# A change to a kernel

A Trainium2 kernel in raw Bass. Each change is traced through the code before it is run; then its result is given, and at the end why.

## The inputs

From the reference program:

~~~python
kernel_name = 'mk_gps_d2_gnn_r32_9100d7'
~~~

The reference program's inputs, by name, type and shape:

~~~text
x: float32 [3125, 256]
src: int32 [50000]
dst: int32 [50000]
L0_gnn_Wv: float32 [256, 256]
L0_gnn_bv: float32 [256]
L0_gnn_wq: float32 [256]
L0_gnn_bq: float32 []
L0_gnn_wk: float32 [256]
L0_gnn_bk: float32 []
L0_mix_Wqkv: float32 [768, 256]
L0_mix_ln1_g: float32 [256]
L0_mix_ln1_b: float32 [256]
L0_mix_W1: float32 [256, 256]
L0_mix_b1: float32 [256]
L0_mix_W2: float32 [256, 256]
L0_mix_b2: float32 [256]
L0_mix_ln2_g: float32 [256]
L0_mix_ln2_b: float32 [256]
L0_ffn_Wr: float32 [256, 8]
L0_ffn_br: float32 [8]
L0_ffn_ln_g: float32 [8, 256]
L0_ffn_ln_b: float32 [8, 256]
L0_ffn_W1: float32 [8, 256, 1024]
L0_ffn_b1: float32 [8, 1024]
L0_ffn_W2: float32 [8, 1024, 256]
L0_ffn_b2: float32 [8, 256]
L1_gnn_W_src: float32 [256, 256]
L1_gnn_b_src: float32 [256]
L1_gnn_W_dst: float32 [256, 256]
L1_gnn_b_dst: float32 [256]
L1_gnn_attn: float32 [256]
L1_mix_kln_weight: float32 [8, 1, 32]
L1_mix_kln_bias: float32 [8, 1, 32]
L1_mix_vln_weight: float32 [8, 1, 32]
L1_mix_vln_bias: float32 [8, 1, 32]
L1_ffn_sW1: float32 [256, 256]
L1_ffn_sb1: float32 [256]
L1_ffn_sW2: float32 [256, 128]
L1_ffn_sb2: float32 [128]
L1_ffn_sW3: float32 [128, 256]
L1_ffn_sb3: float32 [256]
L1_ffn_eW1: float32 [4, 256, 128]
L1_ffn_eb1: float32 [4, 128]
L1_ffn_eW2: float32 [4, 128, 64]
L1_ffn_eb2: float32 [4, 64]
L1_ffn_eW3: float32 [4, 64, 256]
L1_ffn_eb3: float32 [4, 256]
L1_ffn_gW: float32 [256, 4]
L1_ffn_gb: float32 [4]
~~~

## The kernel

This version passes the check below. Parts that the changes do not touch are left out, as marked.

~~~python
import concourse.bass as bass
from concourse import mybir
from contextlib import ExitStack
F32 = mybir.dt.float32
I32 = mybir.dt.int32
U32 = mybir.dt.uint32
ALU = mybir.AluOpType
ACT = mybir.ActivationFunctionType
AX = mybir.AxisListType
P = 128
NODES, D = 3125, 256
NODE_TILES = -(-NODES // P)
# ... lines 13 to 19 left out
GROUP = 5
GROUPS = 84
STEPS = GROUP * GROUPS
HEADS, HD = 8, 32
E0, HID = 8, 1024
SLOT_TILES = 56
# ... lines 26 to 29 left out
class Own:
    def __init__(self, eng, sem):
        self.eng, self.sem = eng, sem
# ... lines 33 to 38 left out
    def wait(self):
        if self.i is None:
            self.eng.wait_ge(self.sem, self.total)
        else:
            self.eng.wait_ge(self.sem, self.i * self.per + (self.total - self.first * self.per))
    def loop(self, i, per, first=0):
        self.i, self.per, self.first, self.at = i, per, first, self.total
    def end(self, last):
        assert self.total - self.at == self.per, (self.total - self.at, self.per)
        self.total += (last - self.first - 1) * self.per
# ... lines 49 to 61 left out
    def sb(self, name, shape, dt=F32):
        return self.ctx.enter_context(self.nc.sbuf_tensor(f"{self.tag}_{name}", shape, dt))
# ... lines 64 to 89 left out
def prepare_edges(nc, S, A):
    with Phase(nc, "prepare_edges") as ph:
# ... lines 92 to 99 left out
        step_row = ph.sb("step_row", [P, STEPS])
        step_col = ph.sb("step_col", [GROUPS, GROUP])
        reached = ph.sb("reached", [EDGE_ROWS, EDGE_CHUNKS, STEPS])
        pick = ph.sb("pick", [EDGE_ROWS, EDGE_CHUNKS, STEPS])
        blk = ph.sb("block_of_step", [P, STEPS])
        blkT = ph.sb("block_of_step_col", [GROUPS, GROUP])
        relR = ph.sb("rel_rows_sb", [GROUPS, GROUP, P])
        keyR = ph.sb("key_rows_sb", [GROUPS, GROUP, P])
        tmpR = ph.sb("tmp_rows", [GROUPS, GROUP, P])
        edge = ph.sb("key_ends", [1, 2])
        keyS = ph.sb("key_scan", [GROUPS, 3, GROUP * P])
        zero = ph.sb("zeros", [P, D])
        loaded, made, own_s, got, rows_out, ends_out, keys_in, zs = (ph.sem(n) for n in (
            "edge_loads", "pool_made", "dve_own", "pe_done", "rows_out", "ends_out", "keys_in", "zero_out"))
        block = ph.block()
        @block.vector
        def _(dve):
# ... lines 117 to 137 left out
            own(v.tensor_copy(S.srcX[:, :], S.ps[:, 0, 0:STEPS]))
            own(v.scalar_tensor_tensor(blk[:, :], step_row[:, :], 1.0, S.ps[:, 2, 0:STEPS], ALU.add, ALU.subtract))
            own(v.scalar_tensor_tensor(blkT[:, :], step_col[:, :], 1.0, S.ps[0:GROUPS, 5, 0:GROUP], ALU.add,
# ... lines 141 to 146 left out
            own(v.scalar_tensor_tensor(S.relX[:, :], blk[:, :], -float(P), S.ps[:, 1, 0:STEPS], ALU.mult, ALU.add))
            for k in range(GROUP):
                src = S.ps[0:GROUPS, 3 + k // 4, (k % 4) * P:(k % 4 + 1) * P]
# ... lines 150 to 153 left out
            own(v.tensor_scalar(S.validX[:, :], S.relX[:, :], 0.0, None, ALU.is_ge))
            own(v.tensor_scalar(keyR[:, :, :], relR[:, :, :], 0.0, None, ALU.is_ge))
            own.wait()
            own(v.scalar_tensor_tensor(S.validX[:, :], S.relX[:, :], float(P - 1), S.validX[:, :], ALU.is_le, ALU.mult))
# ... lines 158 to 174 left out
        def _(sp):
# ... lines 176 to 180 left out
            sp.dma_start(S.rel_dram.rearrange("(k p) e -> p k e", p=GROUPS), relR[:, :, :]).then_inc(rows_out, 16)
            key_rows = S.key_dram[1:1 + STEPS * P].rearrange("(k p e) -> p k e", p=GROUPS, e=P)
# ... lines 183 to 185 left out
            sp.dma_start(S.key_dram[1 + STEPS * P:2 + STEPS * P].rearrange("(a b) -> a b", a=1),
# ... lines 187 to 189 left out
            for o in range(3):
                sp.dma_start(keyS[:, o, :], S.key_dram[o:o + STEPS * P].rearrange("(p e) -> p e", p=GROUPS)
# ... lines 192 to 198 left out
        def _(pool):
# ... lines 200 to 204 left out
            g.iota(S.iota_row[:, :], [[1, P]], base=0, channel_multiplier=0, allow_small_or_imprecise_dtypes=True)
            g.iota(S.iota_col[:, :], [[0, 1]], base=0, channel_multiplier=1, allow_small_or_imprecise_dtypes=True)
            g.iota(step_row[:, :], [[1, STEPS]], base=0, channel_multiplier=0, allow_small_or_imprecise_dtypes=True)
            g.iota(step_col[:, :], [[GROUPS, GROUP]], base=0, channel_multiplier=1,
# ... lines 209 to 215 left out
        def _(pe):
            t = nc.tensor
            pe.wait_ge(own_s, S.picked)
            for c in range(EDGE_CHUNKS):
                st, sp = c == 0, c == EDGE_CHUNKS - 1
                t.matmul(S.ps[:, 0, 0:STEPS], srcF[:, c, :], pick[:, c, :], start=st, stop=sp)
                t.matmul(S.ps[:, 1, 0:STEPS], dstF[:, c, :], pick[:, c, :], start=st, stop=sp)
                t.matmul(S.ps[:, 2, 0:STEPS], S.ones[0:EDGE_ROWS, :], reached[:, c, :], start=st, stop=sp)
            for k in range(GROUP):
                for c in range(EDGE_CHUNKS):
                    st, sp = c == 0, c == EDGE_CHUNKS - 1
                    t.matmul(S.ps[0:GROUPS, 3 + k // 4, (k % 4) * P:(k % 4 + 1) * P],
                             pick[:, c, k * GROUPS:(k + 1) * GROUPS], dstF[:, c, :], start=st, stop=sp)
                for c in range(EDGE_CHUNKS):
                    st, sp = c == 0, c == EDGE_CHUNKS - 1
                    last = t.matmul(S.ps[0:GROUPS, 5, k:k + 1], reached[:, c, k * GROUPS:(k + 1) * GROUPS],
                                    S.ones[0:EDGE_ROWS, 0:1], start=st, stop=sp)
            last.then_inc(got, 1)
RING = 5
def tiles(eng):
    with eng.Fori(0, T5) as i:
        for j in range(RING):
            yield i, i * RING + j, j, i * RING + (j + 1)
def after(eng, sem, n):
    eng.wait_ge(sem, n + RING)
def again(eng, sem, n):
    eng.wait_ge(sem, n)
def bank_again(eng, sem, j, n):
    eng.wait_ge(sem, n + RING - (1 if j == 0 else 2))
# ... lines 245 to 256 left out
def copy_transposed(nc, ph, act, j, n, bank, xT, name="xT"):
# ... lines 258 to 260 left out
def transpose_tile(nc, ph, pe, src, j, bank, ident, name="xT"):
    for c in range(2):
        last = nc.tensor.transpose(ph.ps[:, bank, c * P:(c + 1) * P], src[:, j, c * P:(c + 1) * P], ident[:, :])
    last.then_inc(ph[name + "_psum"], 1)
def project_layer0(nc, S, A):
    with Phase(nc, "project_layer0") as ph:
        ph.ps = S.ps
# ... lines 268 to 288 left out
        def _(sp):
# ... lines 290 to 295 left out
            with sp.Fori(0, T5) as i:
# ... lines 297 to 301 left out
        def _(pool):
            g, made = nc.gpsimd, ph["pool_made"]
# ... lines 304 to 316 left out
        def _(dve):
# ... lines 318 to 334 left out
                v.scalar_tensor_tensor(kf[:, j, :], S.ps[:, kv_bank(j), 0:D], 0.0, neg[:, j, 1, :], ALU.max,
                                       ALU.add).then_inc(ph["k_feature"], 1)
                after(dve, ph["h_biased"], n)
                for m in range(2):
                    ins = v.tensor_tensor_reduce(out=prod[:, j, m, :], in0=hrow[:, j, 0:D], in1=wqk[:, m, :],
                                                 scale=1.0, scalar=0.0, op0=ALU.mult, op1=ALU.add,
                                                 accum_out=qk5[:, m, j:j + 1])
                ins.then_inc(ph["qk_dots"], 1)
                if j == RING - 1:
                    after(dve, ph["qk_dots"], n)
                    v.tensor_copy(S.qk[:, :, bass.ds(i * RING, RING)], qk5[:, :, :])
                    v.tensor_scalar(hrow[:, :, D], qk5[:, 0, :], bqk[:, 0:1], None, ALU.add
                                    ).then_inc(ph["h_done"], 1)
            dve.wait_ge(ph["h_done"], T5)
            own(v.tensor_scalar(S.qk[:, 1, :], S.qk[:, 1, :], bqk[:, 1:2], None, ALU.add))
            after(dve, ph["kv_used"], NODE_TILES)
            dve.wait_ge(ph["pool_made"], 5)
            own(v.tensor_copy(kvs[:, :, :], S.ps[:, 6:8, 0:P + 1]))
            own.wait()
            for c in range(2):
                own(v.tensor_tensor(S.kvbd[:, c, 0:P], kvs[:, c, 0:P], S.head_blocks[:, :], ALU.mult))
                own(v.tensor_scalar(S.kvbd[:, c, P:P + 4], mask4[:, :], kvs[:, c, P:P + 1], None, ALU.mult))
            own.wait()
        @block.scalar
        def _(act):
            a = nc.scalar
            act.wait_ge(ph["eps_done"], 1)
            a.activation(rstd[:, :], rstd[:, :], ACT.Sqrt).then_inc(ph["sqrt_done"], 1)
            for name in ("xT_ready", "q_neg", "q_exp", "k_neg", "k_exp", "v_feature"):
                act.sem_inc(ph[name], RING)
            act.wait_ge(ph["pool_made"], 1)
            for i, t, j, n in tiles(act):
                again(act, ph["kv_psum"], n)
                copy_transposed(nc, ph, act, j, n, 4 + j % 2, xT)
                for m, (psum, neg_s, exp_s, used, bank, off) in enumerate((
                        ("hq_psum", "q_neg", "q_exp", "q_feature", hq_bank(j), D),
                        ("kv_psum", "k_neg", "k_exp", "k_feature", kv_bank(j), 0))):
                    after(act, ph[psum], n)
                    again(act, ph[used], n)
                    a.activation(neg[:, j, m, :], S.ps[:, bank, off:off + D], ACT.Relu, scale=-1.0
                                 ).then_inc(ph[neg_s], 1)
                    if m == 1:
                        again(act, ph["kv_used"], n)
                        a.activation(vf[:, j, :, 0:P], S.ps[:, bank, D:2 * D].rearrange("p (c n) -> p c n", c=2),
                                     ACT.Copy).then_inc(ph["v_feature"], 1)
                        after(act, ph["v_feature"], n)
                    after(act, ph[neg_s], n)
                    a.activation(neg[:, j, m, :], neg[:, j, m, :], ACT.Exp, scale=-1.0).then_inc(ph[exp_s], 1)
        @block.tensor
        def _(pe):
            t_ = nc.tensor
            pe.wait_ge(ph["weights_in"], 32)
            for name in ("xT_psum", "hq_psum", "kv_psum", "kv_used"):
                pe.sem_inc(ph[name], RING)
            def products(j, n):
                after(pe, ph["xn_ready"], n)
                bank_again(pe, ph["xT_ready"], j, n)
                transpose_tile(nc, ph, pe, xn, j, 4 + j % 2, S.ident)
                after(pe, ph["xT_ready"], n)
                for half, (psum, bank) in enumerate((("hq_psum", hq_bank(j)), ("kv_psum", kv_bank(j)))):
                    for used in (("h_biased", "q_feature") if half == 0 else ("k_feature", "v_feature")):
                        bank_again(pe, ph[used], j, n)
                    for c in range(2):
                        ins = t_.matmul(S.ps[:, bank, :], xT[:, j, c, :], W[:, c, half * 512:(half + 1) * 512],
                                        start=c == 0, stop=c == 1)
                    ins.then_inc(ph[psum], 1)
            def group(i, first, last):
                for j in range(RING):
                    products(j, i * RING + (j + 1))
                for j in range(RING):
                    after(pe, ph["k_feature"], i * RING + (j + 1))
                    after(pe, ph["v_feature"], i * RING + (j + 1))
                    rows = LAST_ROWS if last and j == RING - 1 else P
                    for c in range(2):
                        ins = t_.matmul(S.ps[:, 6 + c, 0:P + 1], kf[0:rows, j, c * P:(c + 1) * P],
                                        vf[0:rows, j, c, :], start=first and j == 0, stop=last and j == RING - 1)
                    ins.then_inc(ph["kv_used"], 1)
            group(0, True, False)
            with pe.Fori(1, T5 - 1) as i:
                group(i, False, False)
# ... lines 415 to 434 stand in the diff
    eng.load(regs, S.blockI[0:1, bass.ds(k, 1), 0:GROUP].squeeze(1))
    return [bass.RuntimeValue.of_register_unchecked(r).with_bounds(min_val=0, max_val=NODE_TILES - 1) for r in regs]
def gather_edges(nc, S, ph, block, table, idx, got, relB, work=None):
    ph.for_gathers(*[f"gathered{h}" for h in range(LANES)])
    @block.gpsimd
    def _(pool):
        def indices(i, h, k, n):
            pool.wait_ge(ph["rows_used"], n)
            nc.gpsimd.tensor_copy(idx[:, h, :], S.srcX[:, bass.ds(k * GROUP, GROUP)]).then_inc(ph["idx_ready"], 1)
        indices(0, 0, 0, 1)
        for i, h, k, n, later in groups_ahead(pool, 1):
            if later:
                indices(*later)
            pool.wait_ge(ph[f"kept{h}"], i * 16 + 16)
            pool.wait_ge(ph["idx_ready"], n)
            pool.sem_inc(ph["gather_gate"], 1)
            for j in range(GROUP):
                nc.gpsimd.indirect_dma_start(got[:, h, j, :], None, table,
                                             bass.IndirectOffsetOnAxis(ap=idx[:, h, j:j + 1], axis=0)
                                             ).then_inc(ph[f"gathered{h}"], 16)
    @block.sync
    def _(sp):
        for i, h, k, n in groups(sp):
            sp.wait_ge(ph["hot_ready"], n)
            sp.dma_start(relB[:, h, :], S.rel_dram[bass.ds(k * GROUP, GROUP), :].rearrange("g e -> (g e)")
                         .partition_broadcast(P)).then_inc(ph[f"rel_in{h}"], 16)
    @block.scalar
    def _(act):
        for h in range(LANES):
            act.sem_inc(ph[f"kept{h}"], 16)
        for i, h, k, n in groups(act):
            act.wait_ge(ph[f"gathered{h}"], i * (16 * GROUP) + 16 * GROUP)
            act.dma_start(S.step_dram[bass.ds(k, 1), :, :].rearrange("a p (g d) -> (a p) g d", d=D),
                          got[:, h, :, 0:D]).then_inc(ph[f"kept{h}"], 16)
            if work:
                work(act, h, n)
        for h in range(LANES):
            act.wait_ge(ph[f"kept{h}"], 16 * BODIES + 16)
def onehot_T(nc, S, ph, dve, hot, relB, i, h, n):
    dve.wait_ge(ph[f"rel_in{h}"], i * 16 + 16)
    dve.wait_ge(ph["dst_psum"], n)
    nc.vector.tensor_scalar(hot[:, h, :], relB[:, h, :], S.iota_col[:, 0:1], None, ALU.is_equal
                            ).then_inc(ph["hot_ready"], 1)
def score_layer0(nc, S, A):
    with Phase(nc, "score_layer0") as ph:
        idx = ph.sb("gather_idx", [P, LANES, GROUP], I32)
        got = ph.sb("h_of_sources", [P, LANES, GROUP, D + 1])
        relB = ph.sb("rel_bcast", [P, LANES, GROUP * P])
        hot = ph.sb("dst_onehot_T", [P, LANES, GROUP * P])
        block = ph.block()
        gather_edges(nc, S, ph, block, S.htab_dram, idx, got, relB)
        @block.vector
        def _(dve):
            for name in ("hot_ready", "rows_used"):
                dve.sem_inc(ph[name], LANES)
            for h in range(AHEAD):
                onehot_T(nc, S, ph, dve, hot, relB, 0, h, h + 1)
            for i, h, k, n, later in groups_ahead(dve, AHEAD):
                if later:
                    onehot_T(nc, S, ph, dve, hot, relB, later[0], later[1], later[3])
                dve.wait_ge(ph[f"gathered{h}"], i * (16 * GROUP) + 16 * GROUP)
                dve.wait_ge(ph["dst_psum"], n + LANES)
                nc.vector.tensor_tensor(S.scoreX[:, bass.ds(k * GROUP, GROUP)], S.ps[:, h, 0:GROUP],
                                        got[:, h, :, D], ALU.add).then_inc(ph["rows_used"], 1)
        @block.tensor
        def _(pe):
            pe.sem_inc(ph["dst_psum"], LANES)
            for i, h, k, n in groups(pe):
                blocks = dst_blocks(pe, S, k)
                pe.wait_ge(ph["hot_ready"], n + LANES)
                pe.wait_ge(ph["rows_used"], n)
                for j, b in enumerate(blocks):
                    last = nc.tensor.matmul(S.ps[:, h, j:j + 1], hot[:, h, j * P:(j + 1) * P],
                                            S.qk[:, 1, bass.ds(b, 1)], start=True, stop=True)
                last.then_inc(ph["dst_psum"], 1)
def softmax_weights(nc, S, A, leaky):
    N = GROUP * P
    with Phase(nc, f"softmax_weights_{S.layer}") as ph:
        score = ph.sb("score_scan", [GROUPS, N])
        fwd = ph.sb("max_forward", [GROUPS, N])
        bwd = ph.sb("max_backward", [GROUPS, N])
        ends = ph.sb("row_ends", [GROUPS, 2])
        rows = ph.sb("row_ends_T", [1, 4, GROUPS])
        carry = ph.sb("carry_rows", [1, 2, GROUPS + 1])
        carryT = ph.sb("carry_cols", [GROUPS, 2])
        ps2 = S.ps[:, :, :].rearrange("p b n -> p (b n)")
        block = ph.block()
        @block.vector
        def _(dve):
            v, own = nc.vector, Own(dve, ph["dve_own"])
            if leaky:
                own(v.tensor_scalar(S.weightX[:, :], S.scoreX[:, :], 0.2, None, ALU.mult))
                own.wait()
                own(v.tensor_tensor(S.scoreX[:, :], S.scoreX[:, :], S.weightX[:, :], ALU.max))
                own.wait()
            own(v.tensor_tensor(S.scoreX[:, :], S.scoreX[:, :], S.validX[:, :], ALU.mult))
            own.wait()
            v.tensor_tensor(S.scoreX[:, :], S.scoreX[:, :], S.penX[:, :], ALU.add).then_inc(ph["score_ready"], 1)
            own(v.memset(carry[:, :, :], -BIG))
            dve.wait_ge(ph["score_psum"], 1)
            own(v.tensor_copy(score[:, :], ps2[0:GROUPS, 0:N]))
            own.wait()
            own(v.tensor_tensor_scan(fwd[:, :], S.cut[:, 0, :], score[:, :], -BIG, ALU.add, ALU.max))
            own(v.tensor_tensor_scan(bwd[:, ::-1], S.cut[:, 1, ::-1], score[:, ::-1], -BIG, ALU.add, ALU.max))
            own.wait()
            own(v.tensor_copy(ends[:, 0:1], fwd[:, N - 1:N]))
            v.tensor_copy(ends[:, 1:2], bwd[:, 0:1]).then_inc(ph["ends_ready"], 1)
            dve.wait_ge(ph["ends_psum"], 1)
            own(v.tensor_copy(rows[:, :, :], ps2[0:1, 1024:1024 + 4 * GROUPS].rearrange("p (a n) -> p a n", a=4)))
            own.wait()
            own(v.tensor_tensor_scan(carry[:, 0, 1:GROUPS + 1], rows[:, 2, :], rows[:, 0, :], -BIG, ALU.add, ALU.max))
            own(v.tensor_tensor_scan(carry[:, 1, 0:GROUPS][:, ::-1], rows[:, 3, ::-1], rows[:, 1, ::-1], -BIG, ALU.add,
                                     ALU.max))
            own.wait()
            S.carry_ready = own.total
            dve.wait_ge(ph["carry_psum"], 1)
            own(v.tensor_copy(carryT[:, :], ps2[0:GROUPS, 1536:1538]))
            own.wait()
            own(v.tensor_tensor_scan(fwd[:, :], S.cut[:, 0, :], score[:, :], carryT[:, 0:1], ALU.add, ALU.max))
            own(v.tensor_tensor_scan(bwd[:, ::-1], S.cut[:, 1, ::-1], score[:, ::-1], carryT[:, 1:2], ALU.add,
                                     ALU.max))
            own.wait()
            own(v.tensor_tensor(fwd[:, :], fwd[:, :], bwd[:, :], ALU.max))
            own.wait()
            v.tensor_tensor(score[:, :], score[:, :], fwd[:, :], ALU.subtract).then_inc(ph["shifted"], 1)
            dve.wait_ge(ph["weight_psum"], 1)
            own(v.tensor_tensor(S.weightX[:, :].rearrange("p (q g) -> p q g", g=GROUP),
                                ps2[:, 2048:2048 + STEPS].rearrange("p (g q) -> p q g", g=GROUP),
                                S.validX[:, :].rearrange("p (q g) -> p q g", g=GROUP), ALU.mult))
            own.wait()
        @block.scalar
        def _(act):
            act.wait_ge(ph["shifted"], 1)
            nc.scalar.activation(score[:, :], score[:, :], ACT.Exp).then_inc(ph["exps"], 1)
        @block.tensor
        def _(pe):
            t = nc.tensor
            pe.wait_ge(ph["score_ready"], 1)
            for g in range(GROUP):
                ins = t.transpose(ps2[0:GROUPS, g * P:(g + 1) * P], S.scoreX[:, g::GROUP], S.ident[:, :])
            ins.then_inc(ph["score_psum"], 1)
            pe.wait_ge(ph["ends_ready"], 1)
            idg = S.ident[0:GROUPS, 0:GROUPS]
            for m, col in enumerate((ends[:, 0:1], ends[:, 1:2], S.row_cut[:, 0:1], S.row_cut[:, 1:2])):
                ins = t.transpose(ps2[0:1, 1024 + m * GROUPS:1024 + (m + 1) * GROUPS], col, idg)
            ins.then_inc(ph["ends_psum"], 1)
            pe.wait_ge(ph["dve_own"], S.carry_ready)
            t.transpose(ps2[0:GROUPS, 1536:1537], carry[0:1, 0, 0:GROUPS], S.ident[0:1, 0:1])
            t.transpose(ps2[0:GROUPS, 1537:1538], carry[0:1, 1, 1:GROUPS + 1], S.ident[0:1, 0:1]
                        ).then_inc(ph["carry_psum"], 1)
            pe.wait_ge(ph["exps"], 1)
            for g in range(GROUP):
                ins = t.transpose(ps2[:, 2048 + g * GROUPS:2048 + (g + 1) * GROUPS], score[:, g * P:(g + 1) * P], idg)
# ... lines 588 to 635 stand in the diff
                    nc.tensor.matmul(S.ps[:, j, 0:D + 1], hotw[:, h, j, :], rowsB[:, h, j, :],
                                     start=True, stop=True).then_inc(ph["sums_psum"], 1)
def ln_scratch(ph):
    return (ph.sb("ln_stats", [P, NODE_TILES, 6]), ph.sb("ln_mean_var", [P, NODE_TILES, 2]),
            ph.sb("ln_rstd", [P, NODE_TILES]))
def ln_root(nc, ph, act, rstd):
    act.wait_ge(ph["eps_done"], 1)
    nc.scalar.activation(rstd[:, :], rstd[:, :], ACT.Sqrt).then_inc(ph["sqrt_done"], 1)
def stage_tiles(nc, ph, pool, src, ring, name, used):
    pool.sem_inc(ph[name], RING)
    for i, t, j, n in tiles(pool):
        again(pool, ph[used], n)
        nc.gpsimd.tensor_copy(ring[:, j:j + 1, :], src[:, bass.ds(t, 1), :]).then_inc(ph[name], 1)
def linear_attention(nc, S, A):
    with Phase(nc, "linear_attention") as ph:
        ph.ps = S.ps
        qr = ph.sb("q_ring", [P, RING, D])
        qT = ph.sb("q_T", [P, RING, 2, P])
        z = ph.sb("inv_den", [P, RING, 2, 4])
        tt = ph.sb("attended", [P, RING, 2, P])
        block = ph.block()
        @block.gpsimd
        def _(pool):
            stage_tiles(nc, ph, pool, S.QF, qr, "q_staged", "xT_psum")
        @block.scalar
        def _(act):
            act.sem_inc(ph["xT_ready"], RING)
            for i, t, j, n in tiles(act):
                again(act, ph["num_psum"], n)
                copy_transposed(nc, ph, act, j, n, 4 + j % 2, qT)
        @block.tensor
        def _(pe):
            pe.sem_inc(ph["xT_psum"], RING)
            pe.sem_inc(ph["num_psum"], RING)
            for i, t, j, n in tiles(pe):
                after(pe, ph["q_staged"], n)
                bank_again(pe, ph["xT_ready"], j, n)
                transpose_tile(nc, ph, pe, qr, j, 4 + j % 2, S.ident)
                after(pe, ph["xT_ready"], n)
                bank_again(pe, ph["attended"], j, n)
                for c in range(2):
                    ins = nc.tensor.matmul(S.ps[:, j % 2, c * (P + 4):(c + 1) * (P + 4)], qT[:, j, c, :],
                                           S.kvbd[:, c, :], start=True, stop=True)
                ins.then_inc(ph["num_psum"], 1)
        @block.vector
        def _(dve):
            v = nc.vector
            for name in ("attended", "den_eps", "den_inv"):
                dve.sem_inc(ph[name], RING)
            for i, t, j, n in tiles(dve):
                both = S.ps[:, j % 2, 0:2 * (P + 4)].rearrange("p (c n) -> p c n", c=2)
                after(dve, ph["num_psum"], n)
                v.tensor_scalar_add(z[:, j, :, :], both[:, :, P:P + 4], 1e-6).then_inc(ph["den_eps"], 1)
                after(dve, ph["den_eps"], n)
                v.reciprocal(z[:, j, :, :], z[:, j, :, :]).then_inc(ph["den_inv"], 1)
                after(dve, ph["den_inv"], n)
                for c in range(2):
                    ins = v.tensor_tensor(tt[:, j, c, :].rearrange("p (h m) -> p h m", h=4),
                                          both[:, c, 0:P].rearrange("p (h m) -> p h m", h=4),
                                          z[:, j, c, :].unsqueeze(2).broadcast_to([P, 4, HD]), ALU.mult)
                ins.then_inc(ph["attended"], 1)
                after(dve, ph["attended"], n)
                v.tensor_tensor(S.QF[:, bass.ds(t, 1), :], tt[:, j:j + 1, :, :].rearrange("p a c n -> p a (c n)"),
                                S.XN[:, bass.ds(t, 1), :], ALU.add)
def mix_mlp(nc, S, A):
    with Phase(nc, "mix_mlp") as ph:
        ph.ps = S.ps
        W1 = ph.sb("w1", [P, 2, D])
        W2 = ph.sb("w2", [P, 2, D])
        b1 = ph.sb("b1", [P, 2])
        rows = ph.sb("ln1_g_b_b2", [P, 3, D])
        stats, mv, rstd = ln_scratch(ph)
        x1 = ph.sb("x1_ring", [P, RING, D])
        xs = ph.sb("x1_scaled", [P, RING, D])
        xT = ph.sb("x1_T", [P, RING, 2, P])
        hT = ph.sb("hidden_T", [P, RING, 2, P])
        block = ph.block()
        @block.sync
        def _(sp):
            for dst, src in ((W1, "mW1T"), (W2, "mW2T")):
                sp.dma_start(dst[:, :, :], A[src].rearrange("(c p) n -> p c n", p=P)).then_inc(ph["weights_in"], 16)
            sp.dma_start(b1[:, :], A["mb1"]).then_inc(ph["weights_in"], 16)
            for m, src in enumerate(("ln1_g", "ln1_b", "mb2")):
# ... lines 719 to 783 left out
def add_edge_sums(nc, ph, S, dve):
    v, own = nc.vector, Own(dve, ph["dve_own_sums"])
    inv = S.inv_sum
    own(v.tensor_scalar_max(inv[:, :], S.acc[:, :, D], 1e-30))
# ... lines 788 to 790 left out
    for t in range(NODE_TILES):
        own(v.scalar_tensor_tensor(S.X[:, t, :], S.acc[:, t, 0:D], inv[:, t:t + 1], S.X[:, t, :],
                                   ALU.mult, ALU.add))
    own.wait()
def router(nc, S, A):
    with Phase(nc, "router") as ph:
        ph.ps = S.ps
# ... lines 798 to 807 left out
        def _(sp):
            sp.dma_start(Wr[:, :, :], A["Wr"].rearrange("(c p) n -> p c n", p=P)).then_inc(ph["weights_in"], 16)
            sp.dma_start(br[:, :], bcast(A["br"])).then_inc(ph["weights_in"], 16)
            for m, src in enumerate(("ln2_g", "ln2_b")):
# ... lines 812 to 869 left out
def top_two(nc, own, logits, top, idx, idxf, hot1, hot2, iota8, width):
# ... lines 871 to 879 left out
    for m, hot in enumerate((hot1, hot2)):
        w = hot.shape[2]
        own(v.tensor_tensor(hot[:, :, :], iota8[:, 0:w].unsqueeze(1).broadcast_to([P, NODE_TILES, w]),
                            idxf[:, :, m:m + 1].broadcast_to([P, NODE_TILES, w]), ALU.is_equal))
    own.wait()
def dispatch_plan(nc, S, A):
    with Phase(nc, "dispatch_plan") as ph:
# ... lines 887 to 911 left out
        def _(pool):
            g, made = nc.gpsimd, ph["pool_made"]
# ... lines 914 to 929 left out
        def _(dve):
            v, own = nc.vector, Own(dve, ph["dve_own"])
            top_two(nc, own, S.logits, top, idx, idxf, hot1, hot2, S.iota_row, E0)
            v.tensor_tensor(S.w2[:, :], top[:, :, 1], top[:, :, 0], ALU.subtract).then_inc(ph["gap"], 1)
            own(v.tensor_tensor(both[:, :, :], hot1[:, :, :], hot2[:, :, :], ALU.add))
            dve.wait_ge(ph["pool_made"], 8)
# ... lines 936 to 982 left out
            for m, hot in enumerate((hot1, hot2)):
# ... lines 984 to 1000 left out
            for i, t, j, n in tiles(dve):
                again(dve, ph["listed"], n)
                for m in range(2):
                    v.tensor_scalar(hot_row[:, j, m, :], S.iota_row[:, :], part[:, 0, m, bass.ds(t, 1)], None,
                                    ALU.is_equal)
                    ins = v.tensor_scalar(hot_tile[:, j, m, :], step[:, :], part[:, 1, m, bass.ds(t, 1)],
                                          node_no[:, bass.ds(t, 1)], ALU.is_equal, ALU.mult)
# ... lines 1008 to 1016 left out
        def _(pe):
# ... lines 1018 to 1023 left out
            def five(i, first, last):
                for j in range(RING):
                    after(pe, ph["places"], i * RING + (j + 1))
                    for m in range(2):
                        ins = nc.tensor.matmul(S.ps[:, 2, 0:SLOT_TILES], hot_row[:, j, m, :], hot_tile[:, j, m, :],
                                               start=first and j + m == 0, stop=last and j == RING - 1 and m == 1)
                    ins.then_inc(ph["listed"], 1)
            five(0, True, False)
            with pe.Fori(1, T5 - 1) as i:
# ... lines 1033 to 1055 left out
def experts(nc, S, A):
    HC = HID // P
    with Phase(nc, "experts") as ph:
# ... lines 1059 to 1068 left out
        def pairs(eng, body):
            with eng.Fori(0, SLOT_TILES // 2) as i:
# ... lines 1071 to 1098 left out
        def _(dve):
# ... lines 1100 to 1114 left out
            with dve.Fori(0, SLOT_TILES // 2 - 1) as i:
# ... lines 1116 to 1119 left out
            last = SLOT_TILES // 2 - 1
            xe(1, last, last * 2 + 2)
            y(0, last, last * 2 + 1)
            y(1, last, last * 2 + 2)
        @block.scalar
        def _(act):
# ... lines 1126 to 1143 left out
            with act.Fori(0, SLOT_TILES // 2 - 1) as i:
# ... lines 1145 to 1148 left out
            last = SLOT_TILES // 2 - 1
            gelu(last, 1, None, last * 2 + 2)
            out(last, 0, last * 2, last * 2 + 1)
            out(last, 1, last * 2 + 1, last * 2 + 2)
# ... lines 1153 to 1155 left out
        def _(pe):
# ... lines 1157 to 1186 left out
            with pe.Fori(0, SLOT_TILES // 2 - 1) as i:
# ... lines 1188 to 1191 left out
            last = SLOT_TILES // 2 - 1
            up(1, last, last * 2 + 2)
            down(0, last, last * 2 + 1)
            down(1, last, last * 2 + 2)
# ... lines 1196 to 1257 left out
def project_layer1(nc, S, A):
    with Phase(nc, "project_layer1") as ph:
        ph.ps = S.ps
# ... lines 1261 to 1280 left out
        def _(sp):
            for m, src in enumerate(("Ws", "Wd")):
                sp.dma_start(W[:, :, m, :], A[src].rearrange("(c p) n -> p c n", p=P)).then_inc(ph["weights_in"], 16)
            for m, src in enumerate(("bs", "bd", "kw", "kb", "vw", "vb")):
                sp.dma_start(rows[:, m, :], bcast(A[src])).then_inc(ph["weights_in"], 16)
            sp.dma_start(S.attn[:, :], bcast(A["attn"])).then_inc(ph["weights_in"], 16)
            with sp.Fori(0, T5) as i:
# ... lines 1288 to 1292 left out
        def _(pool):
# ... lines 1294 to 1298 left out
            with pool.Fori(0, T5) as i:
# ... lines 1300 to 1313 left out
        def _(dve):
# ... lines 1315 to 1322 left out
            with dve.Fori(0, T5) as i:
# ... lines 1324 to 1335 left out
                for j in range(RING):
                    for m, row in enumerate((el[:, j, 0:D], er[:, j, :])):
# ... lines 1338 to 1370 left out
        def _(act):
            ln_root(nc, ph, act, rstd)
            act.sem_inc(ph["xT_ready"], RING)
            with act.Fori(0, T5) as i:
# ... lines 1375 to 1383 left out
        def _(pe):
# ... lines 1385 to 1387 left out
            def group(i, first, last):
# ... lines 1389 to 1401 left out
                for j in range(RING):
                    rows_ = LAST_ROWS if last and j == RING - 1 else P
                    for c in range(2):
                        ins = nc.tensor.matmul(S.ps[:, 6 + c, 0:P], kf[0:rows_, j, c * P:(c + 1) * P],
                                               vf[0:rows_, j, c * P:(c + 1) * P], start=first and j == 0,
                                               stop=last and j == RING - 1)
                    ins.then_inc(ph["kv_used"], 1)
            group(0, True, False)
            with pe.Fori(1, T5 - 1) as i:
                group(i, False, False)
            group(T5 - 1, False, True)
def score_layer1(nc, S, A):
    N = GROUP * D
    with Phase(nc, "score_layer1") as ph:
        idx = ph.sb("gather_idx", [P, LANES, GROUP], I32)
        got = ph.sb("el_of_sources", [P, LANES, GROUP, D + 1])
        relB = ph.sb("rel_bcast", [P, LANES, GROUP * P])
        hot = ph.sb("dst_onehot_T", [P, LANES, GROUP * P])
# ... lines 1420 to 1426 left out
        def magnitudes(act, h, n):
            act.wait_ge(ph["rows_used"], n + LANES)
# ... lines 1429 to 1431 left out
        def _(dve):
            v = nc.vector
            for name in ("hot_ready", "rows_used", "dotted"):
                dve.sem_inc(ph[name], LANES)
# ... lines 1436 to 1439 left out
            for i, h, k, n, later in groups_ahead(dve, AHEAD):
                dve.wait_ge(ph[f"gathered{h}"], i * (16 * GROUP) + 16 * GROUP)
                dve.wait_ge(ph["dst_psum"], n + LANES)
# ... lines 1443 to 1445 left out
                if later:
                    onehot_T(nc, S, ph, dve, hot, relB, later[0], later[1], later[3])
# ... lines 1448 to 1453 left out
                dve.wait_ge(ph["dotted"], n + LANES)
                v.tensor_tensor(S.scoreX[:, bass.ds(k * GROUP, GROUP)], dots[:, :], linear[:, h % 2, :], ALU.add)
        @block.tensor
        def _(pe):
            pe.sem_inc(ph["dst_psum"], LANES)
            for i, h, k, n in groups(pe):
                blocks = dst_blocks(pe, S, k)
                pe.wait_ge(ph["hot_ready"], n + LANES)
                pe.wait_ge(ph["dotted"], n + LANES - 2)
                for j, b in enumerate(blocks):
                    nc.tensor.matmul(z(h)[:, j * D:(j + 1) * D], hot[:, h, j * P:(j + 1) * P],
                                     S.QF[:, bass.ds(b, 1), :].squeeze(1), start=True, stop=True)
                    last = nc.tensor.matmul(lin(h)[:, j:j + 1], hot[:, h, j * P:(j + 1) * P],
                                            S.qk[:, 1, bass.ds(b, 1)], start=True, stop=True)
                last.then_inc(ph["dst_psum"], 1)
def mix_layer1(nc, S, A):
    with Phase(nc, "mix_layer1") as ph:
        ph.ps = S.ps
# ... lines 1472 to 1484 left out
        def _(pe):
            pe.sem_inc(ph["xT_psum"], RING)
            pe.sem_inc(ph["m_psum"], RING)
            for i, t, j, n in tiles(pe):
# ... lines 1489 to 1492 left out
                bank_again(pe, ph["added"], j, n)
# ... lines 1494 to 1498 left out
        def _(dve):
            v = nc.vector
            add_edge_sums(nc, ph, S, dve)
            dve.sem_inc(ph["added"], RING)
            dve.sem_inc(ph["xn_added"], RING)
            for i, t, j, n in tiles(dve):
                x = S.X[:, bass.ds(t, 1), :].squeeze(1)
                after(dve, ph["m_psum"], n)
                v.tensor_tensor(x, S.ps[:, j % 2, 0:D], x, ALU.add).then_inc(ph["added"], 1)
                after(dve, ph["added"], n)
                v.tensor_tensor(x, x, S.XN[:, bass.ds(t, 1), :].squeeze(1), ALU.add)
def gates_layer1(nc, S, A):
    with Phase(nc, "gates_layer1") as ph:
        ph.ps = S.ps
# ... lines 1513 to 1535 left out
        def _(dve):
# ... lines 1537 to 1559 left out
            top_two(nc, own, S.logits, top, idx, idxf, hot1, hot2, S.iota_row, 8)
# ... lines 1561 to 1603 left out
        ph.ps = S.ps
# ... lines 1605 to 1622 left out
        ps = S.ps
# ... lines 1624 to 1715 left out
def reset_semaphores(nc):
    with Phase(nc, "reset") as ph:
# ... lines 1718 to 1720 left out
        def _(pool):
            while numbers:
                first = last = numbers.pop(0)
                while numbers and numbers[0] == last + 1:
                    last = numbers.pop(0)
                pool.sem_clear(range(first, last + 1))
# ... lines 1727 to 1736 left out
def build(nc, A, out):
    S = State()
    Phase.numbers.clear()
    with ExitStack() as ctx:
        Phase.lasting = ctx
        def sb(name, shape, dt=F32):
            return ctx.enter_context(nc.sbuf_tensor(name, shape, dt))
        def dram(name, shape, dt=F32):
            return nc.dram_tensor(name, shape, dt, kind="Internal").ap()
        S.ps = ctx.enter_context(nc.psum_tensor("ps", [P, 8, 512], F32))
        S.ident = sb("ident", [P, P])
        S.ones = sb("ones", [P, P])
        S.iota_row = sb("iota_row", [P, P])
        S.iota_col = sb("iota_col", [P, 1])
        S.srcX = sb("src_by_step", [P, STEPS], I32)
        S.relX = sb("rel_by_step", [P, STEPS])
        S.validX = sb("valid_by_step", [P, STEPS])
        S.penX = sb("penalty_by_step", [P, STEPS])
        S.scoreX = sb("score_by_step", [P, STEPS])
        S.weightX = sb("weight_by_step", [P, STEPS])
        S.blockI = sb("block_by_step", [1, GROUPS, 8], I32)
        S.cut = sb("segment_cuts", [GROUPS, 2, GROUP * P])
        S.row_cut = sb("row_has_cut", [GROUPS, 2])
        S.X = sb("x", [P, NODE_TILES, D])
        S.XN = sb("xn", [P, NODE_TILES, D])
        S.QF = sb("q_features", [P, NODE_TILES, D])
        S.acc = sb("edge_sums", [P, NODE_TILES, D + 1])
        S.qk = sb("q_k_scalars", [P, 2, NODE_TILES])
        S.attn = sb("attn_rows", [P, D])
        S.kvbd = sb("kv_blocks", [P, 2, P + 4])
        S.inv_sum = sb("inv_softmax_sum", [P, NODE_TILES])
        S.node_mask = sb("node_mask", [P, NODE_TILES])
        S.logits = sb("logits", [P, NODE_TILES, E0])
        S.wexp = sb("expert_weights", [P, NODE_TILES, E0])
        S.w1 = sb("first_weight", [P, NODE_TILES])
        S.w2 = sb("second_weight", [P, NODE_TILES])
        S.posI = sb("slots_of_node", [P, 2, NODE_TILES], I32)
        S.slot_node = sb("node_of_slot", [P, SLOT_TILES], I32)
        S.expertI = sb("expert_of_tile", [1, SLOT_TILES], I32)
        S.head_blocks = sb("head_blocks", [P, P])
        S.rel_dram = dram("rel_by_step_rows", (STEPS, P))
        S.key_dram = dram("keys", (STEPS * P + 2,))
        S.htab_dram = dram("h_table", (NODES_PAD, D + 1))
        S.step_dram = dram("rows_by_step", (GROUPS, P, GROUP * D))
        S.xn_dram = dram("xn_table", (NODES_PAD, D))
        S.eltab_dram = dram("el_table", (NODES_PAD, D + 1))
        S.y_dram = dram("y_by_slot", (SLOT_ROWS, D))
        S.layer = 0
        S.loads = 0
# ... lines 1786 to 1797 left out
        S.layer = 1
# ... lines 1799 to 1818 left out
    before = np.zeros(EDGE_TILES, np.int32)
# ... lines 1820 to 1849 left out
def kernel(**inputs):
    import numpy as np
    import concourse.bacc as bacc
    from concourse.bass_utils import run_bass_kernel_spmd
# ... lines 1854 to 1860 left out
~~~

## The check

Each version is built for the chip and then run in the instruction-level simulator with its race detector on. The run must end, and the outputs must be finite and agree with the reference within bounds. A version can fail by a data race, a semaphore race, a deadlock, NaN or inf, wrong values, a read of memory that it has not written, or a refusal by the build. The simulator fills memory that was never written with NaN and refuses most reads of bytes that still belong to an earlier tile.

## Change 1, to the kernel above

~~~diff
--- before.py
+++ after.py
@@ -415,20 +415,21 @@
             group(T5 - 1, False, True)
 LANES = 4
 AHEAD = 2
+AGG_LANES = 3
 BODIES = GROUPS // LANES
-def groups(eng):
-    with eng.Fori(0, BODIES) as i:
-        for h in range(LANES):
-            yield i, h, i * LANES + h, i * LANES + (h + 1)
-def groups_ahead(eng, ahead):
-    def four(i, last):
-        for h in range(LANES):
-            i2, h2 = i + (h + ahead) // LANES, (h + ahead) % LANES
-            yield (i, h, i * LANES + h, i * LANES + (h + 1),
-                   None if last and h + ahead >= LANES else (i2, h2, i2 * LANES + h2, i2 * LANES + (h2 + 1)))
-    with eng.Fori(0, BODIES - 1) as i:
-        yield from four(i, False)
-    yield from four(BODIES - 1, True)
+def groups(eng, lanes=LANES):
+    with eng.Fori(0, GROUPS // lanes) as i:
+        for h in range(lanes):
+            yield i, h, i * lanes + h, i * lanes + (h + 1)
+def groups_ahead(eng, ahead, lanes=LANES):
+    def some(i, last):
+        for h in range(lanes):
+            i2, h2 = i + (h + ahead) // lanes, (h + ahead) % lanes
+            yield (i, h, i * lanes + h, i * lanes + (h + 1),
+                   None if last and h + ahead >= lanes else (i2, h2, i2 * lanes + h2, i2 * lanes + (h2 + 1)))
+    with eng.Fori(0, GROUPS // lanes - 1) as i:
+        yield from some(i, False)
+    yield from some(GROUPS // lanes - 1, True)
 def dst_blocks(eng, S, k):
     S.loads += 1
     regs = [eng.alloc_register(f"dst_block{j}_{S.loads}") for j in range(GROUP)]
@@ -588,48 +589,57 @@
             ins.then_inc(ph["weight_psum"], 1)
 def aggregate(nc, S, A):
     with Phase(nc, f"aggregate_{S.layer}") as ph:
-        rowsB = ph.sb("step_rows", [P, LANES, GROUP, D + 1])
-        hotw = ph.sb("weighted_onehot", [P, LANES, GROUP, P])
+        rowsB = ph.sb("step_rows", [P, AGG_LANES, GROUP, D + 1])
+        hotw = ph.sb("weighted_onehot", [P, AGG_LANES, GROUP, P])
+        relw = ph.sb("rel_and_weight", [P, AGG_LANES, 2, GROUP])
+        odd = ph.sb("odd_edge_sums", [P, NODE_TILES, D + 1])
         block = ph.block()
         @block.gpsimd
         def _(pool):
-            nc.gpsimd.memset(S.acc[:, :, :], 0.0).then_inc(ph["pool_made"], 1)
-            nc.gpsimd.memset(rowsB[:, :, :, D:D + 1], 1.0).then_inc(ph["pool_made"], 1)
+            g = nc.gpsimd
+            def columns(i, h, k, n):
+                pool.wait_ge(ph["sums_psum"], n * GROUP)
+                g.tensor_copy(relw[:, h, 0, :], S.relX[:, bass.ds(k * GROUP, GROUP)])
+                g.tensor_copy(relw[:, h, 1, :], S.weightX[:, bass.ds(k * GROUP, GROUP)]).then_inc(ph["columns"], 1)
+            g.memset(rowsB[:, :, :, D:D + 1], 1.0).then_inc(ph["ones_made"], 1)
+            columns(0, 0, 0, 1)
+            for i, h, k, n, later in groups_ahead(pool, 1, AGG_LANES):
+                if later:
+                    columns(*later)
+                pool.wait_ge(ph["columns"], n)
+                pool.sem_inc(ph["weigh_gate"], 1)
+                for j in range(GROUP):
+                    ins = g.tensor_scalar(hotw[:, h, j, :], S.iota_row[:, :], relw[:, h, 0, j:j + 1],
+                                          relw[:, h, 1, j:j + 1], ALU.is_equal, ALU.mult)
+                ins.then_inc(ph["hotw_ready"], 1)
         @block.sync
         def _(sp):
-            for i, h, k, n in groups(sp):
+            for i, h, k, n in groups(sp, AGG_LANES):
                 sp.wait_ge(ph["sums_psum"], n * GROUP)
                 sp.dma_start(rowsB[:, h, :, 0:D], S.step_dram[bass.ds(k, 1), :, :].rearrange(
                     "a p (g d) -> (a p) g d", d=D)).then_inc(ph[f"rows_in{h}"], 16)
         @block.vector
         def _(dve):
             v = nc.vector
-            dve.wait_ge(ph["pool_made"], 2)
-            dve.sem_inc(ph["added"], GROUP)
-            def weigh(h, k, j):
-                return v.tensor_scalar(hotw[:, h, j, :], S.iota_row[:, :], S.relX[:, bass.ds(k * GROUP + j, 1)],
-                                       S.weightX[:, bass.ds(k * GROUP + j, 1)], ALU.is_equal, ALU.mult)
-            dve.wait_ge(ph["sums_psum"], GROUP)
-            for j in range(GROUP):
-                weigh(0, 0, j).then_inc(ph["hotw_ready"], 1)
-            for i, h, k, n, later in groups_ahead(dve, 1):
-                blocks = dst_blocks(dve, S, k)
-                for j, b in enumerate(blocks):
+            v.memset(S.acc[:, :, :], 0.0).then_inc(ph["added"], 1)
+            v.memset(odd[:, :, :], 0.0).then_inc(ph["added"], 1)
+            dve.sem_inc(ph["added"], GROUP - 2)
+            for i, h, k, n in groups(dve, AGG_LANES):
+                for j, b in enumerate(dst_blocks(dve, S, k)):
                     m = n * GROUP + (j + 1 - GROUP)
-                    if later:
-                        if j == 0:
-                            dve.wait_ge(ph["sums_psum"], later[3] * GROUP)
-                        weigh(later[1], later[2], j).then_inc(ph["hotw_ready"], 1)
-                    dve.wait_ge(ph["sums_psum"], m + LANES * GROUP)
-                    dve.wait_ge(ph["added"], m + GROUP - 1)
-                    v.tensor_tensor(S.acc[:, bass.ds(b, 1), :], S.ps[:, j:j + 1, 0:D + 1],
-                                    S.acc[:, bass.ds(b, 1), :], ALU.add).then_inc(ph["added"], 1)
+                    sums = S.acc if j % 2 == 0 else odd
+                    dve.wait_ge(ph["sums_psum"], m + AGG_LANES * GROUP)
+                    dve.wait_ge(ph["added"], m + GROUP - (1 if j == 0 else 2))
+                    v.tensor_tensor(sums[:, bass.ds(b, 1), :], S.ps[:, j:j + 1, 0:D + 1],
+                                    sums[:, bass.ds(b, 1), :], ALU.add).then_inc(ph["added"], 1)
+            dve.wait_ge(ph["added"], STEPS + GROUP)
+            v.tensor_tensor(S.acc[:, :, :], S.acc[:, :, :], odd[:, :, :], ALU.add)
         @block.tensor
         def _(pe):
-            pe.sem_inc(ph["sums_psum"], LANES * GROUP)
-            pe.wait_ge(ph["pool_made"], 2)
-            for i, h, k, n in groups(pe):
-                pe.wait_ge(ph["hotw_ready"], n * GROUP)
+            pe.sem_inc(ph["sums_psum"], AGG_LANES * GROUP)
+            pe.wait_ge(ph["ones_made"], 1)
+            for i, h, k, n in groups(pe, AGG_LANES):
+                pe.wait_ge(ph["hotw_ready"], n)
                 pe.wait_ge(ph[f"rows_in{h}"], i * 16 + 16)
                 for j in range(GROUP):
                     pe.wait_ge(ph["added"], n * GROUP + (j + 1 - GROUP))
~~~

### Trace

1. The diff, in order.
   - `groups` and `groups_ahead` take a `lanes` argument (default 4); `AGG_LANES = 3` is new.
   - In `aggregate`, `rowsB` and `hotw` drop to 3 lanes; `relw` `[P,3,2,5]` and `odd` `[P,25,257]` are added.
   - The weighted one-hots move from Vector to Pool, through `columns`, `weigh_gate` and `hotw_ready` (now one increment per group).
   - The sync loads use 3 lanes.
   - Vector zeroes `S.acc` and `odd`, adds even `j` into `acc` and odd `j` into `odd`, and joins them at the end.
   - The `sums_psum` credit becomes 15, and PE waits on `ones_made` and `hotw_ready >= n`.

2. Loop counts. 84 // 3 = 28 bodies of 3 lanes, so k runs 0..83 and n 1..84. In `some`, the loop covers i = 0..26; at i = 26, h = 2, `later` is (27, 0, 81, 82). The last body gives k = 81, 82, 83, and h = 2 yields `None` since 2 + 1 >= 3. The last slice is columns 415..419 of 420. The other callers keep lanes 4, with 21 bodies. Nothing is skipped or doubled.

3. Space. `odd` adds 25 × 257 × 4 = 25700 bytes and `relw` 120; the dropped lane frees 5140 + 2560. The listed lasting tensors come to about 127400 bytes, and this phase to 15420 + 7680 + 120 + 25700 = 48920. About 176300 bytes is well under the roughly 208 KiB that the Trainium skill's SBUF page calls usable.

4. Pool slots. Can `relw` or `hotw` be overwritten early? `columns` waits `sums_psum >= n * GROUP`, and PE credits 15.
   - n = 1, 2, 3 need 5, 10, 15: met by the credit.
   - n = 4 needs 20: group 1's five matmuls are done, so slot 0 of `hotw` is free.
   - n = 84 needs 420: group 81 is done.

   Group n's `hotw` writes come after `columns(n)` on the same queue, so they inherit that wait. Group n-3's matmuls waited for its one-hots, so the readers of the old `relw` slot have finished too.

5. Pool read after write. Are the two copies into `relw` finished before `tensor_scalar` reads them? The second copy carries `.then_inc(ph["columns"], 1)`, and `pool.wait_ge(ph["columns"], n)` precedes the reads. At group n the copies for n+1 are already queued, but increments come in queue order, so value n means copy n. The GPSIMD page makes an instruction complete when all eight cores are done, with each core taking its FIFO in turn, so the unmarked first copy is also finished. The same argument lets the fifth `tensor_scalar` speak for all five one-hots. `weigh_gate` is waited on by nobody in the printed lines.

6. Legality of the moved work. Pool now reads `S.iota_row` and `relw` and writes `hotw`, all fp32 in SBUF, with `[P,1]` scalars at static positions. The dynamic slice occurs only in `tensor_copy`, a form already used for `idx`. PSUM is untouched by Pool. `S.relX` is written in `prepare_edges`, and `S.weightX` in `softmax_weights`, before this phase.

7. `rowsB`. Sync waits `sums_psum >= 5n` before loading lane h, so group n-3 has been consumed. Each `rows_in{h}` gets 16 per body, and PE waits `i * 16 + 16`. The ones column D is written by the Pool memset, guarded by `ones_made >= 1`; the DMA touches only 0:D. PE no longer waits for the `acc` memset ahead of its loop, but does not read `acc`.

8. PSUM banks. Step m = 5(n-1) + j + 1. PE waits `added >= m`. The opening credit is two memsets plus `sem_inc` of 3, so 5 + done >= m means step m-5 has been read from bank j. For m = 6 it needs step 1; for m = 420, step 415. Vector waits `sums_psum >= m + 15`, which is matmul m complete. A bank is therefore never touched by both.

9. Accumulators. With the looser `added` wait, can two adds to one node block overlap?
   - j = 0 waits m + 4, so step m-1 is done. That step is j = 4 of the previous group, also into `acc`.
   - j = 1 waits m + 3; the previous `odd` add is m-3, covered.
   - j = 2, 3, 4 each follow their own buffer's add at m-2, and m + 3 means exactly that is done.

   Step 1 needs 5, thus both memsets and the credit. Step 2 also needs 5, likewise after both memsets. The overlapping pair m-1, m writes different tensors and reads different banks.

10. A semaphore question: `added` receives memset increments and then `sem_inc` of 3, all from Vector. The PSUM page says a sequencer instruction may fire before an engine instruction ahead of it completes, so the count may reach 3 before the memsets do. Who could be misled? PE's waits for 1..5 in group 1 guard no data, since no bank has a reader yet. Every wait that guards `acc` or `odd` is for 5 or more, and 5 cannot be reached without both memsets: the first add waits behind it. Later values increase one by one in Vector order. Only the detector's attitude to PE waits 1 and 2 being met by either kind of increment remains as a doubt; a single engine is behind both.

11. Deadlock. Pool at group n needs group n-2 summed before it weighs n. PE for n-2 needs one-hots n-2, already issued, its rows, and older adds. Vector needs only matmul m and older adds. At n = 3 Pool needs 20, group 1, whose one-hots were made two iterations before. Every wait points backwards.

12. The join. `dve.wait_ge(ph["added"], STEPS + GROUP)` is 425 = 5 + 420, so both buffers are complete before `acc + odd`. The next reader, `add_edge_sums`, is in another phase. The join carries no increment, as does the last `S.QF` write of `linear_attention`; the boundary's own lines are left out. Column D, the weight sums, is split and joined alike, so only the fp32 summation order changes.

13. Weighing. No buffer is found unguarded, and the counts close at first, middle and last trips. The riskiest new access is the overlapped adds into `acc`, closed by `m + GROUP - (1 if j == 0 else 2)`. The remaining doubt is a detector complaint over the mixed opening increments of `added`. A pass is forecast.

Verdict before the run: it passes the check (chance of passing: 80 in 100).

### Result

The version failed with a semaphore race.

~~~text
SemaphoreRace: PE (I-2162) waits for semaphore $166 aggregate_0_added >= 1, which can be met by DVE (I-1908) (incremented it to 1) and also by DVE (I-1910) (incremented it to 5): on hardware the wait may pass after either.
~~~

## Trying a fix

Step 10 raised this mix of increments but judged it harmless. PE's wait for `added >= 1` belongs to group 1, j = 0. I-1908 fits the `S.acc` memset, which brings `added` to 1 on completion; the `odd` memset makes 2; I-1910 is `dve.sem_inc(ph["added"], GROUP - 2)`, which makes 5. No wait separates that sequencer increment from the running memsets, so it is ordered neither after PE's wait nor after the increment that the wait counted. Change 1 put the memsets on `added`; the old opening was one `sem_inc`. The repair orders the credit after both memset increments. A wait for 2 on the same semaphore does so without another semaphore and keeps the total 5. No other printed opening credit in `aggregate` mixes increments this way.

~~~diff
--- before.py
+++ after.py
@@ -624,4 +624,5 @@
             v.memset(S.acc[:, :, :], 0.0).then_inc(ph["added"], 1)
             v.memset(odd[:, :, :], 0.0).then_inc(ph["added"], 1)
+            dve.wait_ge(ph["added"], 2)
             dve.sem_inc(ph["added"], GROUP - 2)
             for i, h, k, n in groups(dve, AGG_LANES):
~~~

The credit now follows completion of both memsets, so PE's waits for 1 and 2 count memset increments that precede it, and waits for 3 to 5 need the credit too. The total stays 5, so later thresholds and the final 425 are unchanged. The new wait depends only on Vector's own memsets and cannot deadlock. The remaining risk is a second fault hidden by the first, perhaps in Pool's moved work or at the unprinted phase boundary. Chance of passing: 85 in 100.

The patched version passed the check.

The run confirms that the race is gone and that no second fault showed; it was not run on a chip. The new wait really orders the credit behind both memsets, so the patch cures the fault. It orders a little more than before: in group 1, PE's wait for 1 now needs the first memset, and its waits for 2 to 4 need both. The adds needed both already. The code shows no other place to mend.

## Why change 1 failed

The PSUM page of the Trainium skill says that the sequencer waits only for earlier instructions to be dispatched. An increment that a wait did not count is safe if it is ordered after the wait or after the increments that the wait counted. Before the change, `dve.wait_ge(ph["pool_made"], 2)` stood ahead of a single opening increment.

By the code only the checker objects: group 1's PE waits guard banks that nothing in this phase has read yet.

The trace in hindsight. Step 10 found the place and the rule but closed it wrongly: "a single engine is behind both". Being on one engine was taken as an order between the memset increments and the `sem_inc`, although the same step had just cited the PSUM page against that. It cleared the data and left the detector as a doubt. The check fails a wait that two unordered increments can meet, whether or not data depends on it, and that was certain from the printed lines.

Step 13 carries the doubt on but still forecasts a pass. The data argument of step 10 holds, as do steps 4, 8 and 9 on the slot credits, banks and accumulator waits. The patched version leaves the increments of step 10 on `added` and supplies the order that was missing.

To carry over. When a change lets a completion increment and a later `sem_inc` feed one semaphore, check each low threshold for being met by either: sharing an engine does not by itself order them. If the increment that the wait does not count can also meet the wait and is ordered neither after the wait nor after the counted increments, the check fails the version even where no data depends on it.
